# A change to a kernel

A Trainium2 kernel in raw Bass. Each change is traced through the code before it is run; then its result is given, and at the end why.

## The inputs

From the reference program:

~~~python
kernel_name = 'mk_prb_d2_jaxref_r8_c2f5c0'
~~~

The reference program's inputs, by name, type and shape:

~~~text
L0_attn_x: float32 [4, 512, 256]
L0_attn_wq: float32 [256, 256]
L0_attn_bq: float32 [256]
L0_attn_wk: float32 [256, 256]
L0_attn_bk: float32 [256]
L0_attn_wv: float32 [256, 256]
L0_attn_bv: float32 [256]
L0_attn_wo: float32 [256, 256]
L0_attn_bo: float32 [256]
L0_ffn_router_weight: float32 [32, 256]
L0_ffn_e_bias: float32 [32]
L0_ffn_Wg: float32 [32, 176, 256]
L0_ffn_Wu: float32 [32, 176, 256]
L0_ffn_Wd: float32 [32, 256, 176]
L0_ffn_sWg: float32 [352, 256]
L0_ffn_sWu: float32 [352, 256]
L0_ffn_sWd: float32 [256, 352]
L1_attn_Wq: float32 [16, 256]
L1_attn_Wk: float32 [16, 256]
L1_attn_Wog: float32 [256, 256]
L1_attn_Wig: float32 [256, 256]
L1_attn_g_weight: float32 [256]
L1_ffn_gate_weight: float32 [8, 256]
L1_ffn_gate_w: float32 [8, 176, 256]
L1_ffn_up_w: float32 [8, 176, 256]
L1_ffn_down_w: float32 [8, 256, 176]
L1_ffn_sh_gate_w: float32 [352, 256]
L1_ffn_sh_up_w: float32 [352, 256]
L1_ffn_sh_down_w: float32 [256, 352]
~~~

## The kernel

This version passes the check below. Parts that the changes do not touch are left out, as marked.

~~~python
from contextlib import ExitStack
import numpy as np
import concourse.bass as bass
from concourse import mybir
F32 = mybir.dt.float32
F32R = mybir.dt.float32r
ALU = mybir.AluOpType
ACT = mybir.ActivationFunctionType
AX_X = mybir.AxisListType.X
P = 128
D = 256
KD = D // P
BATCH, SEQ = 4, 512
T = BATCH * SEQ
BLK = 512
NBLK = T // BLK
NT = T // P
HEAD = 16
LN_EPS = 1e-5
E0, G0, F0 = 32, 8, 176
# ... lines 21 to 26 left out
KC0, KC1 = 2 * E0 + 1, 2 * E1 + 1
# ... lines 28 to 30 left out
C_ID, C_HEADS, C_CAUSAL, C_START, C_TRI = 0, P, 2 * P, 3 * P, 3 * P + SEQ
C_ALL = C_TRI + G0 * G0 + G1 * G1 + E1 * E1 + 2
C_EPS, C_TINY = C_ALL - 2, C_ALL - 1
C_HSEL = C_ALL
C_ALL += 2 * (D // HEAD)
TINY = 1e-8
V_BQ, V_BO, V_GW, V_ROUTE0 = 0, 2, 4, 6
# ... lines 38 to 49 stand in the diff
ROUTE_AT = LOGITS_AT + 1
# ... lines 51 to 57 stand in the diff
SW = D + D // HEAD
R_BKV, R_EB = 0, 2 * D
R_ALL = R_EB + E0
class Phase:
    def __init__(self, layer, half, first):
        self.layer, self.half, self.first = layer, half, first
        self.tiles = (TILES0, TILES1)[layer]
        self.kc = (KC0, KC1)[layer]
        self.pairs = (self.tiles - 1) // 2
        self.rest = self.tiles - 2 * self.pairs
        self.peel = {0: COMB0_AT // 4 + 1, 1: HALF_DONE // 4 + 1}.get(2 * layer + half, self.pairs)
        self.last = first + self.tiles
PHASES = []
# ... lines 71 to 76 left out
    half = int(ph.layer == 1)
# ... lines 78 to 80 left out
def build(nc, x_t, x_nat, w_attn, vecs, rows, consts, w_gla, moe0, moe1, expand0, expand1, out_t):
    with ExitStack() as ctx:
# ... lines 83 to 86 left out
        def f(ap):
            return ap.bitcast(F32)
        banks = ctx.enter_context(nc.psum_tensor("banks", [P, 8, BLK], F32))
        bank = [banks[:, i, :] for i in range(8)]
        x = sb("x", [P, KD, T])
        xn = sb("xn", [P, KD, T])
        xn_hi = sb("xn_hi", [P, KD, T], F32R)
        xn_lo = sb("xn_lo", [P, KD, T], F32R)
        square = sb("square", [P, 2, KD, BLK])
        std = sb("std", [P, 2, BLK])
        x_tok = x[:].rearrange("p k (c j d) -> p (k c) j d", c=2, d=D)
        turned = square[:].rearrange("p a k n -> p (a k n)").rearrange("p (q j d) -> p q j d", j=2, d=D)
        bn = sb("bn", [P, NT, 6])
        mean_var = sb("mean_var", [P, NT, 2])
        rstd = sb("rstd", [P, NT])
        cst = sb("cst", [P, C_ALL])
# ... lines 103 to 110 left out
        w_raw = sb("w_raw", [P, 2, 3 * D])
# ... lines 112 to 115 left out
        e_raw = sb("e_raw", [P, 2, P])
# ... lines 117 to 171 left out
        const_made = sem("const_made")
        raw_in = [sem(f"raw_in{b}") for b in range(2)]
        x_t_in = sem("x_t_in")
        token_tp = sem("token_tp")
        var_done = sem("var_done")
        std_done = sem("std_done")
        nat_normed = sem("nat_normed")
        norm_tp = sem("norm_tp")
        normed = sem("normed")
        norm_hi = sem("norm_hi")
        norm_lo = sem("norm_lo")
# ... lines 183 to 185 left out
        score_done = sem("score_done")
        comb_done = sem("comb_done")
        comb_tp = sem("comb_tp")
        comb_t_done = sem("comb_t_done")
# ... lines 190 to 197 left out
        q_biased = sem("q_biased")
# ... lines 199 to 204 left out
        state_masked = sem("state_masked")
# ... lines 206 to 208 left out
        attn_nat = sem("attn_nat")
# ... lines 210 to 213 left out
        attn_done = sem("attn_done")
# ... lines 215 to 217 left out
        gu_lo_done = sem("gu_lo_done")
        dn_hi_done = sem("dn_hi_done")
        dn_lo_done = sem("dn_lo_done")
# ... lines 221 to 223 left out
        down_mm = sem("down_mm")
# ... lines 225 to 229 left out
        acc_read = sem("acc_read")
# ... lines 231 to 234 left out
        tokens_out = sem("tokens_out")
# ... lines 236 to 263 left out
        def blk(c):
            return slice(c * BLK, (c + 1) * BLK)
        @block.sync
        def _(sp):
            def tokens_in(c):
                sp.dma_start(x_tok[:, c], x_nat[blk(c), :].rearrange("(j p) d -> p j d", p=P))\
                    .then_inc(x_in[c], 16)
            tokens_in(0)
            sp.dma_start(cst[:], consts).then_inc(const_in, 16)
            tokens_in(1)
            sp.dma_start(vec[:], vecs).then_inc(const_in, 16)
            sp.dma_start(row[:], rows.partition_broadcast(P)).then_inc(const_in, 16)
# ... lines 276 to 287 stand in the diff
                    sp.dma_start(w1_raw[:], w_gla).then_inc(small_in, 16)
                for m in range(2):
                    n = ph.first + m
                    if n >= 2:
# ... lines 292 to 308 stand in the diff
                    sp.wait_ge(gu_lo_done, n - 1)
                    load_tile(ph, n, ph.tiles - 1)
            for half in range(2):
                for a in range(4):
                    kd, c = a // 2, 2 * half + a % 2
                    sp.wait_ge(acc_read, 8 + 4 * half + a + 1)
                    if half == 0:
                        sp.wait_ge(y_added, c + 1)
                    sp.dma_start(out_t[:, kd, blk(c)], x[:, kd, blk(c)]).then_inc(stored, 16)
            sp.wait_ge(stored, 16 * 8)
        @block.gpsimd
        def _(pool):
            nc.gpsimd.memset(mean_w[:], 1.0 / D)
            nc.gpsimd.memset(ones[:], 1.0)
            nc.gpsimd.memset(state[:], 0.0).then_inc(const_made, 1)
            nc.gpsimd.memset(f(kv_hi[:, :, 2 * D:2 * D + 2]), 1.0).then_inc(const_made, 1)
            nc.gpsimd.memset(f(kv_lo[:, :, 2 * D:2 * D + 2]), 0.0).then_inc(const_made, 1)
            nc.gpsimd.memset(f(zero[:]), 0.0).then_inc(const_made, 1)
# ... lines 327 to 330 left out
            for n, (hi, lo, raw) in enumerate(parts):
                nc.gpsimd.tensor_copy(hi, raw).then_inc(small_hi_done, 1)
                pool.wait_ge(small_hi_done, n + 1)
                nc.gpsimd.tensor_tensor(lo, raw, f(hi), ALU.subtract).then_inc(small_lo_done, 1)
# ... lines 335 to 338 left out
            def attention_parts(b):
                if b >= 1:
                    pool.wait_ge(state_mm, 2 * b)
                for t in range(4 * b, 4 * b + 4):
                    pool.wait_ge(kv_biased, t + 1)
                    v = (slice(None), t % 4, slice(D, 2 * D))
                    split(kv_hi[v], kv_lo[v], kv[v], value_hi_done, t + 1)
                k = (slice(None), slice(None), slice(0, D))
                pool.wait_ge(kv_full, b + 1)
                split(kv_hi[k], kv_lo[k], kv[k], kv_hi_done, b + 1).then_inc(kv_lo_done, 1)
                pool.wait_ge(q_full, b + 1)
# ... lines 350 to 355 stand in the diff
                pool.wait_ge(attn_hi_done, b + 1)
                nc.gpsimd.tensor_tensor(a_lo[:, :, b % 2, :], xn[:, :, blk(b)], f(a_hi[:, :, b % 2, :]),
                                        ALU.subtract).then_inc(attn_lo_done, 1)
            for b in range(BATCH):
                attention_parts(b)
                if b >= 1:
                    output_low(b - 1)
# ... lines 363 to 369 stand in the diff
                    pool.wait_ge(norm_hi, n)
                    nc.gpsimd.tensor_tensor(xn_lo[:, :, cols], xn[:, :, cols], f(xn_hi[:, :, cols]),
                                            ALU.subtract).then_inc(norm_lo, 1)
            pool.wait_ge(attn_nat, NT)
            for z in (q_bd[:], k_bd[:], e_bd[:], f(kq_hi[:]), f(kq_lo[:])):
                last = nc.gpsimd.memset(z, 0.0)
            last.then_inc(pool_chain, 1)
            norm_parts(0)
# ... lines 378 to 386 left out
            pool.wait_ge(pool_chain, 2 + BATCH)
            for b in range(BATCH):
                own = (slice(None), slice(None), slice(None), b, slice(32 * b, 32 * b + HEAD))
                nc.gpsimd.tensor_tensor(kq_lo[own], raw, f(kq_hi[own]), ALU.subtract).then_inc(small_lo_done, 1)
# ... lines 391 to 403 left out
            for c in range(NBLK + 1):
                if c < NBLK:
# ... lines 406 to 408 left out
                    nc.gpsimd.tensor_tensor(a_lo[:, :, c % 2, :], xn[:, :, blk(c)], f(a_hi[:, :, c % 2, :]),
                                            ALU.subtract).then_inc(o_lo_done, 1)
# ... lines 411 to 415 left out
        def _(pe):
# ... lines 417 to 420 left out
                return pe.matmul(out, wl[wsl], mh[msl], start=False, stop=stop, skip_group_check=True)
            XN = (xn_hi, xn_lo)
            W0, WO = (w0_hi, w0_lo), (wo_hi, wo_lo)
            KQ, OG = (kq_hi, kq_lo), (og_hi, og_lo)
# ... lines 425 to 432 stand in the diff
                                          x_tok[:, c, j, k * P:(k + 1) * P], cst[:, C_ID:C_ID + P])
                mm.then_inc(norm_tp, 1)
            def logits(tiles, to, n_e, v0):
                for t in tiles:
                    at = t % 8 * n_e
                    for k in range(KD):
                        mm = pe.matmul(to[:, at:at + P], xn[:, k, t * P:(t + 1) * P],
                                       vec[:, v0 + k * P:v0 + (k + 1) * P], start=k == 0, stop=k == 1)
# ... lines 441 to 474 stand in the diff
                mm.then_inc(kv_mm, 1)
            def query_product(b, m):
                if m == 0:
                    pe.wait_ge(kv_biased, 4 * b + 4)
                else:
                    pe.wait_ge(q_biased, 2 * b + 1)
                for k in range(KD):
                    mm = three(side, W0, (everything, k, slice(m * P, m * P + P)),
                               XN, (everything, k, blk(b)), k == 0, k == 1)
                mm.then_inc(q_mm, 1)
            def state_product(b, hb):
                pe.wait_ge(kv_lo_done, b + 1)
# ... lines 487 to 495 stand in the diff
                mm.then_inc(state_mm, 1)
            def ratio_product(t):
                b, j = t // 4, t % 4
                pe.wait_ge(state_lo_done, b + 1)
                pe.wait_ge(q_lo_done, b + 1)
                if j:
                    pe.wait_ge(attn_nat, t)
# ... lines 503 to 509 stand in the diff
                mm.then_inc(ratio_mm, 1)
            def attn_turn(b, k):
# ... lines 512 to 519 stand in the diff
                mm.then_inc(attn_tp, 1)
            def out_product(b, m, start):
                pe.wait_ge(attn_lo_done, b + 1)
                for k in range(KD):
                    mm = three(bank[4 + 2 * m + b % 2][:], WO, (everything, k, slice(m * P, m * P + P)),
                               (a_hi, a_lo), (everything, k, b % 2, everything), start and k == 0, False)
                mm.then_inc(projected, 1)
            def step0(n, end):
                b, m = n // FRAME, n % FRAME
                if b < BATCH and m < QUERY_AT:
# ... lines 530 to 535 stand in the diff
                    state_product(b, end)
                elif b >= 1 and m == TURN_AT:
                    attn_turn(b - 1, end)
                elif 2 <= b < BATCH and m == OUT_PARTS_AT:
                    out_product(b - 2, end, False)
                elif n == COMB0_AT:
                    pe.wait_ge(comb_done, 2)
                    if end == 0:
                        pe.wait_ge(attn_done, 2 * BATCH)
                    else:
                        pe.wait_ge(comb_t_done, 3)
                    combine_turn(2 + end, KC0, side)
            def turn_tokens(half, q):
                if q == 0:
                    pe.wait_ge(acc_read, 4 * (half + 1))
                    if half == 1:
                        pe.wait_ge(comb_t_done, NBLK + 2)
                else:
                    pe.wait_ge(tokens_out, QUARTERS * half + q)
                for j in range(2):
                    t = 8 * half + 2 * q + j
                    for k in range(KD):
                        mm = pe.transpose(side[:, j * D + k * P:j * D + (k + 1) * P],
# ... lines 559 to 565 stand in the diff
                else:
                    pe.wait_ge(normed, n)
                for k in range(KD):
                    for j in range(2):
                        mm = pe.transpose(side[:, (2 * k + j) * P:(2 * k + j + 1) * P],
# ... lines 571 to 577 stand in the diff
                else:
                    pe.wait_ge(gla_act, 1)
                for b in range(BATCH):
                    for k in range(KD):
                        mm = three(side[:], KQ, (everything, k, w, b, everything),
                                   XN, (everything, k, blk(b)), b == 0 and k == 0, b == 3 and k == 1)
                mm.then_inc(gla_kq_mm, 1)
            def combine1(half, s):
                c = 2 * half + s
                pe.wait_ge(comb_done, 3 + half)
                if s == 1:
                    pe.wait_ge(comb_t_done, NBLK + c)
# ... lines 590 to 592 left out
            def chunk_front(i):
                pe.wait_ge(chunk_in, i + 1)
                if i == 0:
                    pe.wait_ge(gla_ready, 1)
                    pe.wait_ge(comb_t_done, 2 * NBLK)
# ... lines 598 to 603 left out
                pe.transpose(side[:, D:D + P], e_bd[:, i].rearrange("p b s -> p (b s)"),
                             cst[:, C_ID:C_ID + P]).then_inc(v_tp, 1)
                pe.matmul(side[:, D + P:D + 2 * P], k_bd[:, i].rearrange("p b s -> p (b s)"),
                          q_bd[:, i].rearrange("p b s -> p (b s)"), start=True, stop=True).then_inc(sc_mm, 1)
            def chunk_back(i):
# ... lines 609 to 614 left out
                for m in range(KD):
# ... lines 616 to 618 left out
                    mm = pe.matmul(o, s_st[:, i % 2, m * P:(m + 1) * P],
                                   q_bd[:, i].rearrange("p b s -> p (b s)"), start=False, stop=True,
                                   skip_group_check=True)
                mm.then_inc(o_mm, 1)
            def mean_square(c):
# ... lines 624 to 626 left out
                for t in range(4 * c, 4 * c + 4):
                    j = t % 4
                    for k in range(KD):
                        mm = pe.matmul(side[:, t:t + P], square[:, c % 2, k, j * P:(j + 1) * P],
                                       mean_w[:], start=k == 0, stop=k == 1)
                mm.then_inc(ms_mm, 1)
# ... lines 633 to 639 left out
            def gate_product(c, m):
# ... lines 641 to 645 left out
                for k in range(KD):
                    three(side[:], OG, (everything, k, slice(D + m * P, D + m * P + P)),
                          XN, (everything, k, blk(c)), k == 0, False)
                for k in range(KD):
                    mm = three(side[:], OG, (everything, k, slice(m * P, m * P + P)),
# ... lines 651 to 662 stand in the diff
                elif half == 1 and KQ_AT <= n < KQ_AT + 2:
                    recurrence_product(n - KQ_AT)
                elif half == 1 and CHUNKS_AT <= n < MEAN_AT:
                    chunk_front(n - CHUNKS_AT)
                elif half == 1 and MEAN_AT <= n < OUT_AT:
                    mean_square(n - MEAN_AT)
                elif half == 1 and OUT_AT <= n < OUT_AT + 3 * NBLK:
# ... lines 670 to 677 left out
            def unit_front(ph, i, tb, ub, beside=False):
                par, s, u, tile = tb % 2, ub % 2, 4 * i + ub, 2 * i + tb
                toks = blk(2 * ph.half + s)
                pe.wait_ge(gu_lo_done, tile + 1)
                if needed(u):
                    pe.wait_ge(weighted, u)
                pe.matmul(bank[2][:], e_sel[0:ph.kc, par, :], comb_t[0:ph.kc, toks],
                          start=True, stop=True).then_inc(cw_mm, 1)
                if needed(u):
                    pe.wait_ge(silu_done, u)
                for k in range(KD):
                    mm = three(bank[0][:], (w_gu_hi, w_gu_lo), (everything, par, slice(k * P, k * P + P)),
                               XN, (everything, k, toks), k == 0, k == 1)
                mm.then_inc(gate_mm, 1)
                if beside:
                    step(ph, ub, 0)
                if needed(u):
                    pe.wait_ge(hid_done, u)
                for k in range(KD):
                    mm = three(bank[1][:], (w_gu_hi, w_gu_lo), (everything, par, slice(D + k * P, D + k * P + P)),
                               XN, (everything, k, toks), k == 0, k == 1)
                mm.then_inc(up_mm, 1)
            def unit_down(ph, i, tb, ub, last=False):
                par, s, u, tile = tb % 2, ub % 2, 4 * i + ub, 2 * i + tb
                pe.wait_ge(dn_lo_done, tile + 1)
                pe.wait_ge(h_lo_done, u + 1)
                for m in range(KD):
                    mm = three(bank[4 + 2 * m + s][:], (w_dn_hi, w_dn_lo), (everything, par, slice(m * P, m * P + P)),
                               (h_hi, h_lo), (everything, s, everything), False, last)
                mm.then_inc(down_mm, 1)
            def step(ph, u, end):
                n = aside(ph, u)
                if ph is PHASES[0]:
                    step0(u, end)
                elif end == 0:
# ... lines 713 to 715 left out
            def experts(ph, begin):
                t0 = ph.first
                def two_tiles(i, tb, ub, beside=False):
                    for j in range(4):
                        unit_front(ph, i, tb + (j + 1) // 2, ub + j + 1, beside)
# ... lines 721 to 727 stand in the diff
                    two_tiles(0, t0 + 2 * i, 2 * t0 + 4 * i, True)
                if ph.peel < ph.pairs:
                    with pe.Fori(ph.peel, ph.pairs) as i:
                        two_tiles(i, t0, 2 * t0)
                beside = ph.layer == 1
# ... lines 733 to 743 stand in the diff
            def begin_half1():
                for m in range(KD):
                    for s in range(2):
                        pe.wait_ge(acc_read, 2 * m + s + 1)
                        out_product(2 + s, m, True)
            def begin1(half):
                def go():
                    for a in range(4):
                        if half == 1:
                            pe.wait_ge(acc_read, 8 + a + 1)
# ... lines 754 to 768 stand in the diff
            def norm_std(c):
                act.wait_ge(var_done, c + 1)
                nc.scalar.activation(rstd[:, 4 * c:4 * c + 4], mean_var[:, 4 * c:4 * c + 4, 1], ACT.Sqrt,
                                     bias=cst[:, C_EPS:C_EPS + 1]).then_inc(std_done, 1)
            def norm_parts(c):
                act.wait_ge(norm_tp, c + 1)
                nc.scalar.copy(xn[:, :, blk(c)], banks[:, 4 + 2 * (c % 2):6 + 2 * (c % 2), :]).then_inc(normed, 1)
                act.wait_ge(normed, c + 1)
                nc.scalar.copy(xn_hi[:, :, blk(c)], xn[:, :, blk(c)]).then_inc(norm_hi, 1)
# ... lines 778 to 799 stand in the diff
                act.wait_ge(q_min, 2 * b + 2)
                nc.scalar.activation(q_exp, q_exp, ACT.Exp).then_inc(q_exped, 1)
            def attn_evac(b, k):
                act.wait_ge(attn_tp, 2 * b + k + 1)
                nc.scalar.copy(xn[:, k, blk(b)], side).then_inc(attn_done, 1)
            def attn_high(b):
                act.wait_ge(attn_done, 2 * b + 2)
                if b >= 2:
                    act.wait_ge(projected, 2 * (b - 1))
# ... lines 809 to 814 stand in the diff
                    attn_evac(b - 1, end)
                if n == COMB0_AT:
                    comb_copy(2 + end, 2 + end, KC0, side)
                if b >= 1 and m == OUT_PARTS_AT and end == 1:
                    attn_high(b - 1)
            def chunk_act(i):
# ... lines 821 to 823 left out
                nc.scalar.copy(v_nat[:, i % 2, :], side[:, 0:D])
                nc.scalar.copy(ke[:, i % 2, :], side[:, D:D + P]).then_inc(v_done, 1)
            def o_out(i):
                act.wait_ge(o_mm, i + 1)
                act.wait_ge(s_done, i + 1)
                for m in range(KD):
                    cp = nc.scalar.copy(
                        xn[:, m, :].rearrange("p (b c s) -> p c b s", b=BATCH, s=CH)[:, i],
                        side[:, D + m * P:D + (m + 1) * P].rearrange("p (b s) -> p b s", b=BATCH))
                cp.then_inc(o_done, 1)
            def o_square(c):
# ... lines 835 to 837 left out
                nc.scalar.activation(square[:, c % 2], xn[:, :, blk(c)], ACT.Square).then_inc(osq_done, 1)
            def o_high(c):
                if c >= 2:
                    act.wait_ge(go_mm, 2 * (c - 1))
                nc.scalar.copy(a_hi[:, :, c % 2, :], xn[:, :, blk(c)]).then_inc(o_hi_done, 1)
# ... lines 843 to 848 stand in the diff
                    nc.scalar.copy(turned[:, q], side.rearrange("p (j d) -> p j d", d=D)).then_inc(tokens_out, 1)
                elif n == STD_AT:
                    act.wait_ge(var_done, NBLK + half + 1)
                    nc.scalar.activation(rstd[:, tiles], mean_var[:, tiles, 1], ACT.Sqrt, bias=eps)\
# ... lines 853 to 859 stand in the diff
                    if half == 1:
                        act.wait_ge(gla_kq_mm, 1)
                        nc.scalar.activation(rec_q[:], side[:], ACT.Silu).then_inc(gla_act, 1)
                    act.wait_ge(score_done, 3 + half)
                    nc.scalar.activation(pick[:, tiles, 0:E1], score[:, tiles, 0:E1], ACT.Exp)\
                        .then_inc(softmax_exp, 1)
                elif COMB_AT <= n < HALF_DONE:
                    c = 2 * half + n - COMB_AT
                    comb_copy(c, NBLK + c, KC1, side)
                elif half == 1 and n == KQ_AT + 1:
                    act.wait_ge(gla_kq_mm, 2)
                    nc.scalar.activation(rec_k[:], side[:], ACT.Sigmoid).then_inc(gla_act, 1)
                    act.wait_ge(gla_act, 2)
                    nc.scalar.activation(std[:, 0, :], rec_k[:], ACT.Sigmoid, scale=-1.0).then_inc(gla_act, 1)
                elif half == 1 and CHUNKS_AT <= n < MEAN_AT:
                    chunk_act(n - CHUNKS_AT)
                elif half == 1 and n == OUT_AT - 1:
                    act.wait_ge(ms_mm, NBLK)
                    nc.scalar.activation(rstd[:], side[:, 0:NT], ACT.Sqrt, bias=eps).then_inc(rms_std, 1)
# ... lines 879 to 902 left out
            def split_gu(ph, i, tb):
                par = tb % 2
                act.wait_ge(raw_in[par], 32 * i + 32 * (tb // 2 + 1))
                if needed(4 * i + 2 * tb - 2):
                    act.wait_ge(up_mm, 4 * i + (2 * tb - 2))
                nc.scalar.copy(e_sel[0:ph.kc, par, :], e_raw[0:ph.kc, par, :]).then_inc(gu_hi_done, 1)
                nc.scalar.copy(w_gu_hi[:, par, :], w_raw[:, par, 0:2 * D]).then_inc(gu_hi_done, 1)
            def split_dn(i, tb):
# ... lines 911 to 913 left out
                nc.scalar.copy(w_dn_hi[:, par, :], w_raw[:, par, 2 * D:3 * D]).then_inc(dn_hi_done, 1)
            def unit(ph, ph_next, i, tb, ub, beside=False):
# ... lines 916 to 919 left out
                nc.scalar.activation(gate[:, s, :], bank[0][:], ACT.Silu).then_inc(silu_done, 1)
# ... lines 921 to 930 left out
                nc.scalar.copy(h_hi[:, s, :], gate[:, s, :]).then_inc(h_hi_done, 1)
                if beside:
                    step(ph, ub, 1)
            def experts(ph):
                t0 = ph.first
# ... lines 936 to 954 left out
        def _(dve):
            links = [0]
            def link(ins):
                links[0] += 1
                ins.then_inc(chain, 1)
                dve.wait_ge(chain, links[0])
# ... lines 961 to 963 left out
            def stats(tiles, tokens):
                for n, t in enumerate(tiles):
                    last = v.bn_stats(bn[:, t, :], tokens(n))
                link(last)
                for t in tiles:
                    last = v.bn_aggr(mean_var[:, t, :], bn[:, t, :])
                return last
            def normalise(tiles, tokens):
                for n, t in enumerate(tiles):
                    last = v.tensor_scalar(tokens(n), tokens(n), mean_var[:, t, 0:1], rstd[:, t:t + 1],
                                           ALU.subtract, ALU.mult)
                last.then_inc(nat_normed, 1)
            def norm_stats(c):
                dve.wait_ge(x_in[c], 16)
                stats(range(4 * c, 4 * c + 4), lambda j: x_tok[:, c, j, :]).then_inc(var_done, 1)
            def norm_apply(c):
                dve.wait_ge(std_done, c + 1)
                link(v.reciprocal(rstd[:, 4 * c:4 * c + 4], rstd[:, 4 * c:4 * c + 4]))
                normalise(range(4 * c, 4 * c + 4), lambda j: x_tok[:, c, j, :])
# ... lines 983 to 995 stand in the diff
                                ALU.subtract).then_inc(norm_lo, 1)
            def wide(nt, n):
                return tuple(c[:, 0:nt * n * n].rearrange("p (t a b) -> p t a b", t=nt, a=n) for c in compare)
# ... lines 999 to 1012 left out
            def combine_parts(tiles, w, n_e):
                link(v.tensor_copy(comb[:, tiles, 0:n_e].bitcast(F32R), w))
                v.tensor_tensor(comb[:, tiles, n_e:2 * n_e], w, comb[:, tiles, 0:n_e], ALU.subtract)
                v.memset(comb[:, tiles, 2 * n_e:2 * n_e + 1], 1.0).then_inc(comb_done, 1)
            def route0(half, piece):
                nt = NT // 2
                tiles = slice(nt * half, nt * half + nt)
                sc, pk, rp, gr, total = (t[:, tiles] for t in (score, pick, rep, group, tot))
                group_order = (gr, nt, G0, cst[:, C_TRI:C_TRI + G0 * G0])
                if piece == 0:
                    dve.wait_ge(score_done, half + 1)
# ... lines 1024 to 1076 left out
            def query_bias(b, m):
# ... lines 1078 to 1081 left out
                v.tensor_scalar(qf[:, m, :], side, vec[:, V_BQ + m:V_BQ + m + 1], None, ALU.add).then_inc(q_biased, 1)
                dve.wait_ge(q_biased, u + 1)
# ... lines 1084 to 1087 left out
            def mask_state(u):
# ... lines 1089 to 1095 left out
                v.tensor_scalar(state[:, hb, D:SW], cst[:, own:own + D // HEAD], side[:, D:D + 1], None,
                                ALU.mult).then_inc(state_masked, 1)
            def ratio(t):
# ... lines 1099 to 1104 left out
                v.tensor_tensor(a_nat[:, t % 4].rearrange("p (h e) -> p h e", h=nh),
                                side[:, 0:D].rearrange("p (h e) -> p h e", h=nh),
                                inv[:].unsqueeze(2).to_broadcast([P, nh, HEAD]), ALU.mult).then_inc(attn_nat, 1)
            def step0(n, end):
                b, m = n // FRAME, n % FRAME
                if b < BATCH and m < QUERY_AT:
                    kv_bias(4 * b + 2 * (m - KV_AT) + end)
                if b < BATCH and m == QUERY_AT:
                    query_bias(b, end)
                if b >= 1 and RATIO_AT <= m < RATIO_AT + 2:
                    ratio(4 * (b - 1) + 2 * (m - RATIO_AT) + end)
                if b < BATCH and m == EXP_AT and end == 1:
                    dve.wait_ge(kv_exped, b + 1)
                    elu_plus_one(kv[:, :, 0:D], kv_exp).then_inc(kv_full, 1)
                if b < BATCH and m == EXP_AT + 1 and end == 1:
                    dve.wait_ge(q_exped, b + 1)
# ... lines 1121 to 1126 stand in the diff
                nt = NT // 2
                tiles = slice(nt * half, nt * half + nt)
                w8, ex, total = score[:, tiles, 0:E1], pick[:, tiles, 0:E1], tot[:, tiles]
                two = ex.rearrange("p t (g e) -> p t g e", g=G1)
                gr, masked, sel = group[:, tiles, 0:G1], rep[:, tiles, 0:E1], rep[:, tiles, E1:2 * E1]
                t1 = C_TRI + G0 * G0
                group_order = (gr, nt, G1, cst[:, t1:t1 + G1 * G1])
                expert_order = (masked, nt, E1, cst[:, t1 + G1 * G1:t1 + G1 * G1 + E1 * E1])
                if n == LOGITS_AT:
                    dve.wait_ge(logits_done, NBLK + half + 1)
                    link(v.tensor_copy(w8, side[:, 0:nt * E1].rearrange("p (t e) -> p t e", e=E1)))
                    link(v.tensor_reduce(total[:, :, 0], w8, AX_X, ALU.max))
                    v.tensor_tensor(w8, w8, total.to_broadcast([P, nt, E1]), ALU.subtract).then_inc(score_done, 1)
# ... lines 1140 to 1160 left out
            def decays(part):
                decay, first = std[:, 0, :], std[:, 1, :]
# ... lines 1163 to 1207 left out
            def diagonal(c):
                if c >= 2:
                    dve.wait_ge(spread_mm, c - 1)
                for j in range(4):
                    last = v.tensor_scalar(std[:, c % 2, j * P:(j + 1) * P], cst[:, C_ID:C_ID + P],
                                           rstd[:, 4 * c + j:4 * c + j + 1], None, ALU.mult)
                last.then_inc(diag_done, 1)
            def output(c, part):
# ... lines 1216 to 1224 left out
                last = v.scalar_tensor_tensor(out=xn[:, m, blk(c)], in0=xn[:, m, blk(c)],
                                              scalar=vec[:, V_GW + m:V_GW + m + 1], in1=og_gate[:, m, :],
                                              op0=ALU.mult, op1=ALU.mult)
                if m == 1:
                    last.then_inc(y_done, 1)
            def step1(half, n):
# ... lines 1231 to 1240 stand in the diff
                    if n == STD_AT:
                        dve.wait_ge(std_done, NBLK + half + 1)
                        own = rstd[:, 8 * half:8 * half + 8]
                        link(v.reciprocal(own, own))
                    for q in range(2 * (n - STD_AT), 2 * (n - STD_AT) + 2):
                        t = 8 * half + 2 * q
                        normalise(range(t, t + 2), lambda j: turned[:, q, j, :])
# ... lines 1248 to 1272 left out
            def split_gu(i, tb):
# ... lines 1274 to 1277 left out
                v.tensor_tensor(w_gu_lo[:, par, :], w_raw[:, par, 0:2 * D], f(w_gu_hi[:, par, :]),
                                ALU.subtract).then_inc(gu_lo_done, 1)
            def split_dn(i, tb):
# ... lines 1281 to 1284 left out
                v.tensor_tensor(w_dn_lo[:, par, :], w_raw[:, par, 2 * D:3 * D], f(w_dn_hi[:, par, :]),
                                ALU.subtract).then_inc(dn_lo_done, 1)
            def unit(split, i, tb, ub, ph=None):
# ... lines 1288 to 1290 left out
                v.tensor_tensor(gate[:, s, :], gate[:, s, :], bank[2][:], ALU.mult).then_inc(weighted, 1)
# ... lines 1292 to 1295 left out
                v.tensor_tensor(gate[:, s, :], gate[:, s, :], bank[1][:], ALU.mult).then_inc(hid_done, 1)
# ... lines 1297 to 1307 left out
            def experts(ph):
                t0 = ph.first
# ... lines 1310 to 1397 left out
        "moe0": _feature_tiles(TILES0, *(a[f"L0_ffn_{n}"] for n in ("Wg", "Wu", "Wd", "sWg", "sWu", "sWd"))),
        "moe1": _feature_tiles(TILES1, *(a[f"L1_ffn_{n}"] for n in ("gate_w", "up_w", "down_w", "sh_gate_w",
                                                                  "sh_up_w", "sh_down_w"))),
# ... lines 1401 to 1413 left out
~~~

## The check

Each version is built for the chip and then run in the instruction-level simulator with its race detector on. The run must end, and the outputs must be finite and agree with the reference within bounds. A version can fail by a data race, a semaphore race, a deadlock, NaN or inf, wrong values, a read of memory that it has not written, or a refusal by the build. The simulator fills memory that was never written with NaN and refuses most reads of bytes that still belong to an earlier tile.

## Change 1, to the kernel above

~~~diff
--- before.py
+++ after.py
@@ -38,12 +38,14 @@
 V_ROUTE1 = V_ROUTE0 + KD * P
 V_ALL = V_ROUTE1 + KD * P
 FRAME = 8
-KV_AT, QUERY_AT, EXP_AT, STATE_AT = 0, 2, 3, 5
-RATIO_AT, TURN_AT, OUT_PARTS_AT = 3, 6, 7
+KV_AT, QUERY_AT, EXP_AT, STATE_AT = 0, 2, 3, 6
+RATIO_AT, TURN_AT, OUT_PARTS_AT = 3, 5, 7
 ROUTE0_AT = (7, 15, 23, 31, 32, 33, 34)
 COMB0_AT = BATCH * FRAME + FRAME - 1
+WIDTH0_AT, LOGITS0_AT = RATIO_AT, TURN_AT
+NORMS0 = 2 + 4
 QUARTERS = 4
-TOKENS_AT = 0
+TOKENS_AT = 1
 STD_AT = TOKENS_AT + QUARTERS
 WIDTH_AT = STD_AT + 1
 LOGITS_AT = WIDTH_AT + QUARTERS
@@ -51,7 +53,7 @@
 COMB_AT = ROUTE_AT + 6
 HALF_DONE = COMB_AT + 2
 KQ_AT = ROUTE_AT
-DECAY_AT = COMB_AT
+DECAY_AT = COMB_AT - 1
 CHUNKS_AT = DECAY_AT + 6
 MEAN_AT = CHUNKS_AT + SEQ // 32
 OUT_AT = MEAN_AT + NBLK
@@ -276,12 +278,22 @@
             for c in range(2, NBLK):
                 tokens_in(c)
             sp.dma_start(w0_raw[:], w_attn).then_inc(small_in, 16)
-            sp.wait_ge(norm_tp, NBLK)
-            sp.dma_start(x[:], x_t).then_inc(x_t_in, 16)
             def load_tile(ph, n, m):
                 src, sel = ((moe0, expand0), (moe1, expand1))[ph.layer]
                 sp.dma_start(w_raw[:, n % 2, :], src[m]).then_inc(raw_in[n % 2], 16)
                 sp.dma_start(e_raw[0:ph.kc, n % 2, :], sel[m]).then_inc(raw_in[n % 2], 16)
+            def load_pairs(ph, first, last):
+                with sp.Fori(first, last) as i:
+                    for j in range(2):
+                        n = ph.first + 2 + j
+                        sp.wait_ge(dn_lo_done, 2 * i + (n - 1))
+                        sp.wait_ge(gu_lo_done, 2 * i + (n - 1))
+                        src, sel = ((moe0, expand0), (moe1, expand1))[ph.layer]
+                        b = n % 2
+                        sp.dma_start(w_raw[:, b, :], src[bass.ds(2 * i + (2 + j), 1), :, :]
+                                     .rearrange("a p n -> p (a n)")).then_inc(raw_in[b], 16)
+                        sp.dma_start(e_raw[0:ph.kc, b, :], sel[bass.ds(2 * i + (2 + j), 1), :, :]
+                                     .rearrange("a p n -> p (a n)")).then_inc(raw_in[b], 16)
             for ph in PHASES:
                 if ph.layer == 1 and ph.half == 0:
                     sp.wait_ge(attn_nat, NT)
@@ -292,17 +304,14 @@
                         sp.wait_ge(dn_lo_done, n - 1)
                         sp.wait_ge(gu_lo_done, n - 1)
                     load_tile(ph, n, m)
-                with sp.Fori(0, (ph.tiles - 2) // 2) as i:
-                    for j in range(2):
-                        n = ph.first + 2 + j
-                        sp.wait_ge(dn_lo_done, 2 * i + (n - 1))
-                        sp.wait_ge(gu_lo_done, 2 * i + (n - 1))
-                        src, sel = ((moe0, expand0), (moe1, expand1))[ph.layer]
-                        b = n % 2
-                        sp.dma_start(w_raw[:, b, :], src[bass.ds(2 * i + (2 + j), 1), :, :]
-                                     .rearrange("a p n -> p (a n)")).then_inc(raw_in[b], 16)
-                        sp.dma_start(e_raw[0:ph.kc, b, :], sel[bass.ds(2 * i + (2 + j), 1), :, :]
-                                     .rearrange("a p n -> p (a n)")).then_inc(raw_in[b], 16)
+                pairs = (ph.tiles - 2) // 2
+                if ph is PHASES[0]:
+                    load_pairs(ph, 0, FRAME)
+                    sp.wait_ge(norm_tp, NORMS0)
+                    sp.dma_start(x[:], x_t).then_inc(x_t_in, 16)
+                    load_pairs(ph, FRAME, pairs)
+                else:
+                    load_pairs(ph, 0, pairs)
                 if ph.tiles % 2:
                     n = ph.last - 1
                     sp.wait_ge(dn_lo_done, n - 1)
@@ -350,6 +359,12 @@
                 if b >= 1:
                     pool.wait_ge(ratio_mm, 4 * b)
                 split(q_hi[:], q_lo[:], qf[:], q_hi_done, b + 1).then_inc(q_lo_done, 1)
+                if b == 0:
+                    for q in range(QUARTERS):
+                        cols = slice((8 + 2 * q) * P, (8 + 2 * q + 2) * P)
+                        pool.wait_ge(norm_hi, 2 + q + 1)
+                        nc.gpsimd.tensor_tensor(xn_lo[:, :, cols], xn[:, :, cols], f(xn_hi[:, :, cols]),
+                                                ALU.subtract).then_inc(norm_lo, 1)
                 pool.wait_ge(state_masked, 2 * b + 2)
                 split(state_hi[:], state_lo[:], state[:], state_hi_done, b + 1).then_inc(state_lo_done, 1)
             def output_low(b):
@@ -363,7 +378,7 @@
             output_low(BATCH - 1)
             def norm_parts(half):
                 for q in range(QUARTERS):
-                    n = NBLK + QUARTERS * half + q + 1
+                    n = NORMS0 + QUARTERS * half + q + 1
                     cols = slice((8 * half + 2 * q) * P, (8 * half + 2 * q + 2) * P)
                     pool.wait_ge(normed, n)
                     nc.gpsimd.tensor_copy(xn_hi[:, :, cols], xn[:, :, cols]).then_inc(norm_hi, 1)
@@ -425,8 +440,6 @@
             everything = slice(None)
             def to_width(c):
                 pe.wait_ge(nat_normed, c + 1)
-                if c >= 2:
-                    pe.wait_ge(normed, c - 1)
                 for k in range(KD):
                     for j in range(4):
                         mm = pe.transpose(bank[4 + 2 * (c % 2) + k][:, j * P:(j + 1) * P],
@@ -441,34 +454,40 @@
                 mm.then_inc(logits_done, 1)
             def logits0(c):
                 pe.wait_ge(normed, c + 1)
-                logits(range(4 * c, 4 * c + 4), bank[2 + c // 2], E0, V_ROUTE0)
+                logits(range(4 * c, 4 * c + 4), bank[2], E0, V_ROUTE0)
             def combine_turn(c, kc, to):
                 for j in range(4):
                     mm = pe.transpose(to[0:kc, j * P:(j + 1) * P], comb[:, 4 * c + j, 0:kc], cst[:, C_ID:C_ID + P])
                 mm.then_inc(comb_tp, 1)
             pe.wait_ge(const_in, 48)
-            for c in range(NBLK):
+            for c in range(2):
                 to_width(c)
-                if c >= 1:
-                    logits0(c - 1)
-            logits0(NBLK - 1)
+            for c in range(2):
+                logits0(c)
             pe.wait_ge(comb_done, 1)
             for c in range(2):
                 combine_turn(c, KC0, bank[c])
             side = bank[3]
+            def turn_width0(q):
+                pe.wait_ge(nat_normed, 2 + q + 1)
+                if q == 0:
+                    pe.wait_ge(q_biased, 2)
+                else:
+                    pe.wait_ge(norm_hi, 2 + q)
+                for k in range(KD):
+                    for j in range(2):
+                        t = 8 + 2 * q + j
+                        mm = pe.transpose(side[:, (2 * k + j) * P:(2 * k + j + 1) * P],
+                                          x_tok[:, t // 4, t % 4, k * P:(k + 1) * P], cst[:, C_ID:C_ID + P])
+                mm.then_inc(norm_tp, 1)
             def kv_product(t):
                 b = t // 4
-                pe.wait_ge(norm_lo, b + 1)
+                pe.wait_ge(norm_lo, b + 1 if b < 2 else NORMS0)
                 pe.wait_ge(small_lo_done, 3)
-                if t == 0:
-                    pe.wait_ge(score_done, 2)
-                    pe.wait_ge(const_made, 4)
-                elif t % 4:
+                if t % 4:
                     pe.wait_ge(kv_biased, t)
-                elif b == 1:
-                    pe.wait_ge(state_masked, 2)
-                else:
-                    pe.wait_ge(attn_done, 2 * (b - 1))
+                elif b >= 1:
+                    pe.wait_ge(state_masked, 2 * b)
                 for k in range(KD):
                     mm = three(side, XN, (everything, k, slice(t * P, t * P + P)),
                                W0, (everything, k, slice(D, 3 * D)), k == 0, k == 1)
@@ -487,9 +506,10 @@
                 if hb == 1:
                     pe.wait_ge(state_masked, 2 * b + 1)
                 elif b == 0:
-                    pe.wait_ge(q_biased, 2)
-                else:
-                    pe.wait_ge(attn_nat, 4 * b)
+                    pe.wait_ge(const_made, 4)
+                    pe.wait_ge(score_done, 2)
+                else:
+                    pe.wait_ge(attn_done, 2 * b)
                 for j in range(4):
                     mm = three(side[:, 0:D + 2], (kv_hi, kv_lo), (everything, j, slice(hb * P, hb * P + P)),
                                (kv_hi, kv_lo), (everything, j, slice(D, 2 * D + 2)), j == 0, j == 3)
@@ -503,7 +523,7 @@
                 elif b + 1 < BATCH:
                     pe.wait_ge(q_biased, 2 * (b + 1) + 2)
                 else:
-                    pe.wait_ge(attn_done, 2 * b)
+                    pe.wait_ge(state_masked, 2 * BATCH)
                 for hb in range(2):
                     mm = three(side[:, 0:SW], (q_hi, q_lo), (everything, hb, slice(j * P, j * P + P)),
                                (state_hi, state_lo), (everything, hb, everything), hb == 0, hb == 1)
@@ -512,8 +532,6 @@
                 pe.wait_ge(attn_nat, 4 * b + 4)
                 if k == 1:
                     pe.wait_ge(attn_done, 2 * b + 1)
-                elif b + 1 < BATCH:
-                    pe.wait_ge(state_masked, 2 * (b + 1) + 2)
                 for j in range(4):
                     mm = pe.transpose(side[:, j * P:(j + 1) * P], a_nat[:, j, k * P:(k + 1) * P],
                                       cst[:, C_ID:C_ID + P])
@@ -530,6 +548,11 @@
                     kv_product(4 * b + 2 * (m - KV_AT) + end)
                 elif b < BATCH and m == QUERY_AT:
                     query_product(b, end)
+                elif b == 0 and WIDTH0_AT <= m < WIDTH0_AT + 2:
+                    turn_width0(2 * (m - WIDTH0_AT) + end)
+                elif b == 0 and m == LOGITS0_AT:
+                    pe.wait_ge(normed, NORMS0)
+                    logits(range(8 + 4 * end, 12 + 4 * end), side, E0, V_ROUTE0)
                 elif b >= 1 and RATIO_AT <= m < RATIO_AT + 2:
                     ratio_product(4 * (b - 1) + 2 * (m - RATIO_AT) + end)
                 elif b < BATCH and m == STATE_AT:
@@ -559,7 +582,7 @@
                                           x[:, k, t * P:(t + 1) * P], cst[:, C_ID:C_ID + P])
                 mm.then_inc(token_tp, 1)
             def turn_width(half, q):
-                n = NBLK + QUARTERS * half + q
+                n = NORMS0 + QUARTERS * half + q
                 pe.wait_ge(nat_normed, n + 1)
                 if q == 0:
                     pe.wait_ge(tokens_out, QUARTERS * (half + 1))
@@ -571,7 +594,7 @@
                                           turned[:, q, j, k * P:(k + 1) * P], cst[:, C_ID:C_ID + P])
                 mm.then_inc(norm_tp, 1)
             def recurrence_product(w):
-                pe.wait_ge(norm_lo, NBLK + 2 * QUARTERS)
+                pe.wait_ge(norm_lo, NORMS0 + 2 * QUARTERS)
                 pe.wait_ge(small_lo_done, 4 + BATCH)
                 if w == 0:
                     pe.wait_ge(score_done, 4)
@@ -651,12 +674,12 @@
                                (a_hi, a_lo), (everything, k, c % 2, everything), False, k == 1)
                 mm.then_inc(go_mm, 1)
             def step1(half, n):
-                if n < STD_AT:
+                if TOKENS_AT <= n < STD_AT:
                     turn_tokens(half, n - TOKENS_AT)
                 elif WIDTH_AT <= n < LOGITS_AT:
                     turn_width(half, n - WIDTH_AT)
                 elif n == LOGITS_AT:
-                    pe.wait_ge(normed, NBLK + QUARTERS * (half + 1))
+                    pe.wait_ge(normed, NORMS0 + QUARTERS * (half + 1))
                     logits(range(8 * half, 8 * half + 8), side, E1, V_ROUTE1)
                 elif COMB_AT <= n < HALF_DONE:
                     combine1(half, n - COMB_AT)
@@ -721,7 +744,6 @@
                         unit_down(ph, i, tb + j // 2, ub + j)
                         if beside:
                             step(ph, ub + j + 1, 1)
-                unit_front(ph, 0, t0, 2 * t0, True)
                 begin()
                 step(ph, 2 * t0, 1)
                 for i in range(ph.peel):
@@ -733,11 +755,21 @@
                 for u in range(2 * (t0 + 2 * ph.pairs), 2 * ph.last):
                     if u + 1 < 2 * ph.last:
                         unit_front(ph, 0, (u + 1) // 2, u + 1, beside)
+                    elif ph is not PHASES[-1]:
+                        first_front(PHASES[PHASES.index(ph) + 1])
                     unit_down(ph, 0, u // 2, u, last=u // 2 == ph.last - 1)
                     if beside and u + 1 < 2 * ph.last:
                         step(ph, u + 1, 1)
+            def first_front(ph):
+                if ph.layer == 0:
+                    pe.wait_ge(norm_lo, (2, NORMS0)[ph.half])
+                else:
+                    pe.wait_ge(norm_lo, NORMS0 + QUARTERS * (ph.half + 1))
+                pe.wait_ge(comb_t_done, NBLK * ph.layer + 2 * ph.half + 2)
+                unit_front(ph, 0, ph.first, 2 * ph.first, True)
             def begin_half0():
                 pe.wait_ge(const_made, 4)
+                pe.wait_ge(normed, 2)
                 for a in range(4):
                     pe.matmul(bank[4 + a][:], zero[:], xn_hi[:, 0, blk(0)], start=True, stop=False,
                               skip_group_check=True)
@@ -754,15 +786,10 @@
                         pe.matmul(bank[4 + a][:], zero[:], xn_hi[:, 0, blk(0)], start=True, stop=False,
                                   skip_group_check=True)
                 return go
-            pe.wait_ge(norm_lo, 2)
-            pe.wait_ge(comb_t_done, 2)
-            pe.wait_ge(normed, NBLK)
+            first_front(PHASES[0])
             experts(PHASES[0], begin_half0)
-            pe.wait_ge(comb_t_done, NBLK)
             experts(PHASES[1], begin_half1)
             for half in range(2):
-                pe.wait_ge(norm_lo, NBLK + QUARTERS * (half + 1))
-                pe.wait_ge(comb_t_done, NBLK + 2 * (half + 1))
                 experts(PHASES[2 + half], begin1(half))
         @block.scalar
         def _(act):
@@ -778,22 +805,30 @@
             def norm():
                 norm_std(0)
                 norm_std(1)
-                for c in range(NBLK):
-                    norm_parts(c)
-                    if c + 2 < NBLK:
-                        norm_std(c + 2)
+                norm_parts(0)
+                norm_parts(1)
+                norm_std(2)
+                norm_std(3)
             act.wait_ge(const_in, 48)
             norm()
-            for half in range(2):
+            def scores(half, source):
                 act.wait_ge(logits_done, 2 * half + 2)
                 nc.scalar.activation(score[:, 8 * half:8 * half + 8].rearrange("p t e -> p (t e)"),
-                                     bank[2 + half][:, 0:8 * E0], ACT.Sigmoid).then_inc(score_done, 1)
+                                     source[:, 0:8 * E0], ACT.Sigmoid).then_inc(score_done, 1)
+            scores(0, bank[2])
             def comb_copy(c, n, kc, source):
                 act.wait_ge(comb_tp, n + 1)
                 nc.scalar.copy(comb_t[0:kc, blk(c)], source[0:kc, :]).then_inc(comb_t_done, 1)
             for c in range(2):
                 comb_copy(c, c, KC0, bank[c])
             side = bank[3]
+            def norm_quarter(q):
+                n = 2 + q + 1
+                cols = slice((8 + 2 * q) * P, (8 + 2 * q + 2) * P)
+                act.wait_ge(norm_tp, n)
+                nc.scalar.copy(xn[:, :, cols], side.rearrange("p (k n) -> p k n", k=KD)).then_inc(normed, 1)
+                act.wait_ge(normed, n)
+                nc.scalar.copy(xn_hi[:, :, cols], xn[:, :, cols]).then_inc(norm_hi, 1)
             def exponentials(b):
                 act.wait_ge(kv_min, 4 * b + 4)
                 nc.scalar.activation(kv_exp, kv_exp, ACT.Exp).then_inc(kv_exped, 1)
@@ -809,6 +844,10 @@
                 nc.scalar.copy(a_hi[:, :, b % 2, :], xn[:, :, blk(b)]).then_inc(attn_hi_done, 1)
             def step0(n, end):
                 b, m = n // FRAME, n % FRAME
+                if b == 0 and WIDTH0_AT <= m < WIDTH0_AT + 2:
+                    norm_quarter(2 * (m - WIDTH0_AT) + end)
+                if b == 0 and m == LOGITS0_AT and end == 1:
+                    scores(1, side)
                 if b < BATCH and m == EXP_AT and end == 0:
                     exponentials(b)
                 if b >= 1 and m == TURN_AT:
@@ -843,6 +882,8 @@
             def step1(half, n):
                 eps = cst[:, C_EPS:C_EPS + 1]
                 tiles = slice(8 * half, 8 * half + 8)
+                if n < TOKENS_AT:
+                    return
                 if n < STD_AT:
                     q = n - TOKENS_AT
                     act.wait_ge(token_tp, QUARTERS * half + q + 1)
@@ -853,7 +894,7 @@
                         .then_inc(std_done, 1)
                 elif n < LOGITS_AT:
                     q = n - WIDTH_AT
-                    act.wait_ge(norm_tp, NBLK + QUARTERS * half + q + 1)
+                    act.wait_ge(norm_tp, NORMS0 + QUARTERS * half + q + 1)
                     nc.scalar.copy(xn[:, :, (8 * half + 2 * q) * P:(8 * half + 2 * q + 2) * P],
                                    side.rearrange("p (k n) -> p k n", k=KD)).then_inc(normed, 1)
                 elif n == ROUTE_AT:
@@ -983,13 +1024,17 @@
             def norm():
                 norm_stats(0)
                 norm_stats(1)
-                for c in range(NBLK):
-                    norm_apply(c)
-                    if c >= 1:
-                        norm_low(c - 1)
-                    if c + 2 < NBLK:
-                        norm_stats(c + 2)
-                norm_low(NBLK - 1)
+                norm_apply(0)
+                norm_apply(1)
+                norm_stats(2)
+                norm_low(0)
+                norm_stats(3)
+                norm_low(1)
+                dve.wait_ge(std_done, NBLK)
+                link(v.reciprocal(rstd[:, 8:NT], rstd[:, 8:NT]))
+            def norm_quarter(q):
+                t = 8 + 2 * q
+                normalise(range(t, t + 2), lambda j: x_tok[:, (t + j) // 4, (t + j) % 4, :])
             def norm_low(c):
                 dve.wait_ge(norm_hi, c + 1)
                 v.tensor_tensor(xn_lo[:, :, blk(c)], xn[:, :, blk(c)], f(xn_hi[:, :, blk(c)]),
@@ -1121,6 +1166,9 @@
                     elu_plus_one(qf[:], q_exp).then_inc(q_full, 1)
                 if b < BATCH and m == STATE_AT:
                     mask_state(2 * b + end)
+                if 1 <= n <= 2 and end == 1:
+                    norm_quarter(2 * n - 2)
+                    norm_quarter(2 * n - 1)
                 if n in ROUTE0_AT and end == 1:
                     route0(1, ROUTE0_AT.index(n))
             def route1(half, n):
@@ -1231,10 +1279,11 @@
                 if half == 1 and CHUNKS_AT <= n < MEAN_AT:
                     chunk_scores(n - CHUNKS_AT)
             def step1_end(half, n):
-                if n < STD_AT:
-                    t = 8 * half + 2 * n
-                    dve.wait_ge(tokens_out, QUARTERS * half + n + 1)
-                    last = stats(range(t, t + 2), lambda j: turned[:, n, j, :])
+                if TOKENS_AT <= n < STD_AT:
+                    q = n - TOKENS_AT
+                    t = 8 * half + 2 * q
+                    dve.wait_ge(tokens_out, QUARTERS * half + q + 1)
+                    last = stats(range(t, t + 2), lambda j: turned[:, q, j, :])
                     if n == STD_AT - 1:
                         last.then_inc(var_done, 1)
                 if STD_AT <= n < STD_AT + 2:
~~~

### Trace

1. Hunks in order.
 - Constants: STATE_AT 6, TURN_AT 5, NORMS0 = 6, TOKENS_AT 1, DECAY_AT = COMB_AT - 1.
 - SP: the wait and load of `x` move between `load_pairs(ph, 0, FRAME)` and the remaining pairs.
 - Pool: four `xn_lo` quarters in `attention_parts(0)`; `norm_parts` counts from NORMS0.
 - PE prologue: blocks 0 and 1 only, logits in bank 2. New `turn_width0` and later logits in `side` (bank 3). Waits of kv, state, ratio and turn products change.
 - PE phases: `first_front(next)` is issued before the last `unit_down`; `begin_half0` waits `normed` 2.
 - ACT: `norm`, `scores`, `norm_quarter`, and step1 offsets.
 - DVE: `norm`, `norm_quarter` at n = 1 and 2, step1_end offsets.

2. Prologue cycle? DVE does stats 0, 1, apply 0, 1, stats 2, low 0, stats 3, low 1, then waits `std_done` 4. ACT does std 0, 1, parts 0, 1, std 2, 3. Parts 0 needs PE `norm_tp` 1, which needs `nat_normed` 1. Std 3 needs `var_done` 4, issued by DVE after low 0, which needs only `norm_hi` 1. Low 1 needs `norm_hi` 2 from parts 1. No cycle. PE `to_width(0)` and `(1)` use banks 4,5 and 6,7 once each, so the removed `normed` wait guarded nothing still present.

3. Counts. `nat_normed`, `norm_tp`, `normed`, `norm_hi` and `norm_lo` each reach 2 in the prologue and 6 after four quarters, then 10 and 14. `turn_width` uses n = 6 + 4*half + q and waits n + 1; ACT waits 6 + 4*half + q + 1; Pool `norm_parts` begins at 7. `logits_done`: two prologue calls and two in step 5 give 4; ACT `scores(1, side)` waits 4, and DVE in step1 waits 5. These agree.

4. Could the DVE and Pool increments of `norm_lo` meet out of order? Pool's third needs `norm_hi` 3, from ACT after `norm_tp` 3, from a PE transpose issued after `first_front` waited `norm_lo` 2. Both DVE increments are therefore earlier.

5. `norm_quarter` on DVE: q = 0 gives t = 8, so `x_tok[:, 2, 0]` and `[2, 1]`; q = 3 gives t = 14, so `[3, 2]` and `[3, 3]`. The lambda binds the outer t, not the loop variable inside `normalise`. The scalars in `rstd[:, 8:NT]` come from a reciprocal closed by `link`, as the Trainium skill on VectorE requires for same-engine read-after-write. Mean values are behind `std_done` 4, which follows `var_done` 4.

6. Bank 3, frame 0. kv products at n = 0, 1: t = 0 is the bank's first user, and the kv products read nothing that `const_made` counts; the ones columns are read in `state_product`, which now waits for it. Query at n = 2 waits `kv_biased` 4. `turn_width0(0)` waits `q_biased` 2. For q = 1, `norm_hi` 3 follows `act.wait_ge(normed, n)`, so the ACT read of bank 3 is over. Logits at n = 5 wait `normed` 6. The second call starts at column 128 and writes after the first; its last tile spans columns 224 to 352, inside the bank. State at n = 6 waits `score_done` 2, incremented by ACT's read of `side`. Each reader is closed.

7. Bank 3, frame b >= 1: kv, query, ratio at 3 and 4, turn at 5, state at 6. kv for b = 1 waits `state_masked` 2, for b = 3 waits 6: the preceding state product. Ratio with b+1 < 4 waits `q_biased` 2(b+1)+2; in frame 4, with no query, it waits `state_masked` 8. Turn waits `attn_nat` 4b+4. State b waits `attn_done` 2b, which is the turn of b-1. At n = 39, `attn_done` 8 closes the final turn. The PE/ACT/DVE accesses to this bank, which the Trainium skill on PSUM says must not coincide, are separated by these waits.

8. Pool placement in b = 0: could state wait on Pool while Pool waits on state? `kv_lo_done` 1 is given before the quarters. Quarters need `norm_hi` 3 to 6 from n = 3 and 4, and only then does Pool wait `state_masked` 2 from n = 6. kv for blocks 2 and 3 waits `norm_lo` 6. `attn_evac(2)` overwrites `xn` block 2 behind PE instructions that waited this 6, so Pool's reads are finished. q_hi and state_hi are still rewritten only after `ratio_mm` 4*b.

9. Does the `x` load overwrite live tokens? `norm_tp` 6 means all PE reads of `x_tok`, and hence the DVE writes before them, are finished. SP reaches that wait after eight pair loads; the last needs `dn_lo_done` 17, far beyond n = 4, so it does not block. The number of phase-0 tiles is hidden, but `peel` is 39 // 4 + 1 = 10 pairs, hence more than eight pair loads exist. Consumers of `x_t_in` are in left-out lines.

10. `begin_half0`: banks 4 to 7 were read only by `norm_parts(0)` and `(1)`, closed by `normed` 2; `xn_hi` block 0 lies behind `norm_lo` 2. Banks 0, 1 and 2 for the first unit are behind `comb_t_done` 2, which ACT gives after `scores(0, bank[2])`.

11. Phase boundaries. `first_front(next)` comes before the last `unit_down`, so anything it awaits must not follow the DVE's accumulator evacuation. For phases 0 to 1 and 1 to 2, step n = 0 is now empty since TOKENS_AT = 1; `turn_tokens` with `acc_read` 4 or 8 comes in the following unit, after `begin()`. `norm_lo` 6, 10, 14 and `comb_t_done` 4, 6, 8 come from earlier side steps. Waits on `silu_done`, `weighted` and `hid_done` name the last unit, which does not need its own down product. `gu_lo_done` for the next phase's first tile needs a split placed inside the last units; ACT's `unit(ph, ph_next, ...)` takes the next phase, but the deciding lines are left out.

12. Boundary 2 to 3: `first_front` calls `step(ph, 2*t0, 0)` there too. `aside` and TILES1 are hidden, so which recurrence or output step it is cannot be read. In the interior, the same `step(n, 0)` already precedes `unit_down(n-1)`. Only a need for DVE work of unit n, placed after evacuation, would form a cycle; no printed line shows such a need. This stays a residual risk.

13. Step1 offsets: tokens n = 1 to 4, q = n - 1 on PE, ACT and DVE; `var_done` at n = 4; reciprocal at 5; normalise quarters at 5 and 6; turns at 6 to 9; logits 10; route 11 to 16; comb 17 and 18. KQ is 11 and 12, so `gla_act` 3 precedes decays at 16. CHUNKS_AT remains 22. HALF_DONE 19 gives peel 5, covering units to 20. Whether `decays` shares scratch with the last route piece is in left-out lines; both are DVE work.

14. Weighing: counts, bank 3 handovers and data lifetimes close on printed lines. The riskiest new access is `turn_width0` writing bank 3 between query and state, closed by `q_biased` 2, `norm_hi` 2+q, `normed` 6 and `score_done` 2. The early first unit could deadlock only through unseen lines. The forecast is a pass, with a hang as the leading alternative.

Verdict before the run: it passes the check (chance of passing: 73 in 100).

### Result

The version failed with a data race.

~~~text
PsumBankConflict: PSUM bank conflict (core 0): DVE READ(banks) and the earlier PE WRITE(banks) both use PSUM bank 4, partitions 0-31, and nothing orders them: the earlier instruction is PE instruction #4142 and engine DVE is only synchronized with PE instructions through #4141.
Prior Instruction I-3185 :  PE Matmult out=[dt.float32@banks_set+2048:[[4096, 128], [1, 512]]] in=[dt.float32r@xn_hi_set:[[4096, 128], [1, 512]], dt.float32r@zero_set:[[128, 128], [1, 128]]] start_tensor_calc=True stop_tensor_calc=False tile_size=(128, 128) tile_position=(0, 0) 
Current Instruction I-8073 : DVE TensorScalarPtr wait:S[down_mm]>=188 out=[dt.float32@x_set+1024:[[4096, 128], [1, 512]]] in=[dt.float32@banks_set+2048:[[4096, 128], [1, 512]], dt.float32@vec_set+2:[[518, 128], [1, 1]], dt.float32@x_set+1024:[[4096, 128], [1, 512]]] op0=AluOpType.add reverse0=False op1=AluOpType.add reverse1=False apply_transpose=False is_tensor_scalar_addr=False is_scalar_tensor_tensor=True is_tensor_tensor_scan=False negate_second_output=False  update:S[acc_read]++1
~~~

## Trying a fix

The message sets a DVE read of bank 4, which waits `down_mm` 188, against PE's zeroing matmul #4142. The read adds the bank to `x_set+1024`, block 2 of `x`, with a bias from `vec_set+2`, that is `V_BO`: it evacuates layer 0, half 1. The write is the first of `begin1(0)`, which waits `acc_read` only for `half == 1`. Before the change, `unit_front` ran step 0 before `begin()`, and there `turn_tokens(1, 0)` waited `acc_read` 8. `TOKENS_AT = 1` moves that wait behind `begin()`. So PE may zero the bank unread. Each zeroing needs its own bank's evacuation: counts 5 to 8 for half 0, 9 to 12 for half 1. Waiting in `begin1` keeps `first_front` early. `begin_half1` already waits 1 to 4; `begin_half0` has no earlier accumulator.

~~~diff
--- before.py
+++ after.py
@@ -782,6 +782,5 @@
                 def go():
                     for a in range(4):
-                        if half == 1:
-                            pe.wait_ge(acc_read, 8 + a + 1)
+                        pe.wait_ge(acc_read, 4 + 4 * half + a + 1)
                         pe.matmul(bank[4 + a][:], zero[:], xn_hi[:, 0, blk(0)], start=True, stop=False,
                                   skip_group_check=True)
~~~

Each zeroing matmul now follows the DVE read that gives the count for its bank; half 1 keeps its old values. No new cycle is expected, since the last `unit_down` is issued before `begin()` and the evacuation needs that product. The remaining risk is a second fault hidden behind this one: the early first unit between phases 2 and 3, or `DECAY_AT` sharing scratch in left-out lines. A pass is more likely than not. Chance of passing: 77 in 100.

The patched version passed the check.

The pass confirms that the per-bank wait in `begin1` closes the race, and that no hang and no fault in scratch shared around `DECAY_AT` followed; the patched version was not run on a chip. The patch cures the fault. It keeps `first_front` before the last `unit_down` and gives up only a zeroing of banks 4 to 7 ahead of their evacuation, which was never safe. The DVE lines that increment `acc_read` are left out; that counts 5 to 8 belong to banks 4 to 7 in this order is inferred from the waits in `begin_half1` and before the final stores.

## Why change 1 failed

By the Trainium skill's PSUM page, a first matmul overwrites the data, and a PE write at the same time as a VectorE read in one bank and quadrant raises `PSUM_COLLISION`, so the fault is real on a chip too.

The trace in hindsight. Step 11 had the fact and dropped it: "`turn_tokens` with `acc_read` 4 or 8 comes in the following unit, after `begin()`". It used this only to rule out a deadlock and never asked what then kept `begin()` off banks 4 to 7. Step 10 checked `begin_half0` alone. No step visited `begin1`, whose printed `if half == 1:` leaves half 0 without a wait.

Step 14's claim that "data lifetimes close on printed lines" is therefore false for the sums in banks 4 to 7, although its claim about bank 3 stands. It also took `turn_width0` for the riskiest new access, and named a hang as the main alternative.

Step 9 also miscounted. The last of the eight pair loads has i = 7, n = 3, so it needs `dn_lo_done` 14 + 2 = 16, not 17; its conclusion stands. The hang that steps 11 and 12 left open did not come: the patched version keeps the early `first_front` and passes.

To carry over. When a change shifts a step number so that a slot becomes empty, list the waits that slot carried and check every later access on that engine, here the `start=True` zeroing in `begin1(0)`, that relied on them without a wait of its own.
